# Shifted-key attention, tanh recurrence and routed expert MLPs over sorted tokens

A Trainium2 kernel in raw Bass, and a series of changes to it. Each change is traced through the code, then its result is given.

The first part runs attention over 16 chunks of 512 columns, with the PE, ACT, DVE and Pool ordered by counting semaphores. The second part walks `SLOTS`: each slot may prepare one MoE job (statistics, normalised tokens, logits, slot numbers), run the expert tiles of another, gather a third, and advance two chunks of a tanh recurrence. Each half of a slot has 32 steps; on the PE and ACT the recurrence steps, the tile pieces from `pieces_after` and the preparation steps are interleaved at fixed step numbers. The DVE computes statistics and normalisation and takes tile results, while the Pool turns statistics into mean and rstd and issues scatters and gathers. PSUM banks 6 and 7 alternate between recurrence chunks: the input term is written first and `recurrence_step` adds to it, while bank 1 is shared in turn by transposes, logit rows and recurrence outputs.

## The inputs

The reference program's inputs, by name, type and shape:

~~~text
L0_attn_a_x: float32 [16, 512, 128]
L0_attn_a_W_qkv: float32 [384, 128]
L0_attn_a_b_qkv: float32 [384]
L0_attn_a_W_out: float32 [128, 128]
L0_attn_a_b_out: float32 [128]
L0_attn_a_W_gate: float32 [128, 128]
L0_attn_a_b_gate: float32 [128]
L0_attn_a_scale_gain: float32 [11, 16]
L0_attn_a_W_qscale: float32 [11, 8]
L0_attn_a_identity_bypass: float32 [16]
L0_attn_b_A: float32 [128, 128]
L0_attn_b_B: float32 [128, 128]
L0_attn_b_C: float32 [128, 128]
L0_attn_b_gamma: float32 [128]
L0_attn_b_beta: float32 [128]
L0_ffn_Wg: float32 [8, 128]
L0_ffn_W1: float32 [8, 128, 512]
L0_ffn_b1: float32 [8, 512]
L0_ffn_W2: float32 [8, 512, 128]
L0_ffn_b2: float32 [8, 128]
~~~

## The kernel

This version passes the check below. Parts that the changes do not touch are left out, as marked.

~~~python
from collections import namedtuple
from contextlib import ExitStack
import numpy as np
import concourse.bass as bass
from concourse import mybir
F32 = mybir.dt.float32
F32R = mybir.dt.float32r
I32 = mybir.dt.int32
ACT = mybir.ActivationFunctionType
ALU = mybir.AluOpType
X_AXIS = mybir.AxisListType.X
ds = bass.ds
P = 128
NB, NT, D, H, NS, NE, NH = 16, 512, 128, 16, 11, 8, 512
HD = D // H
TILES = NB * NT // P
TT = P // NB
CT = 32
CW = CT * NB
TPC = CW // P
CHUNKS = NT // CT
Job = namedtuple("Job", "first chunks tiles slots")
def job(first, chunks):
    tiles = chunks * CW // P
    return Job(first, chunks, tiles, -(-(tiles + NE - 1) // PACK) * PACK)
PACK = 8
assert NE == 8
JOB = [job(0, 4), job(4, 4), job(8, 4), job(12, 4)] + [job(0, 4), job(4, 4), job(8, 4), job(12, 2), job(14, 2)]
JOBS, PASS1 = len(JOB), 4
CHUNKS_BEFORE = [sum(x.chunks for x in JOB[:n]) for n in range(JOBS + 1)]
TILES_BEFORE = [sum(x.tiles for x in JOB[:n]) for n in range(JOBS + 1)]
SLOTS_BEFORE = [sum(x.slots for x in JOB[:n]) for n in range(JOBS + 1)]
GT, ST = max(x.tiles for x in JOB), max(x.slots for x in JOB)
GC = GT * P // CW
HC = NH // P
RING = 8
EPS = 1e-5
D4 = [0.4829629131445341, 0.8365163037378079, 0.2241438680420134, -0.1294095225512604]
POW = [1 << m for m in range(9)]
TRI = [3 << m for m in range(8)]
PAD = 96 * NB
C_ID, C_UP, C_BLK, C_SEL = 0, 128, 256, 384
C_HM = C_SEL + 64
C_REV = C_HM + H
C_KT = C_REV + NE
C_SI = C_KT + GT
C_PW = C_SI + ST
C_KEPT = C_PW + ST
C_ESEL = C_KEPT
C_ALL = C_ESEL + 8 * P
# ... lines 51 to 67 left out
    def __init__(self, eng, sem):
        self.eng, self.sem, self.base, self.n = eng, sem, 0, 0
    def enter(self, start, i, per):
        self.base, self.n = i * per + start, 0
    def leave(self, total):
        self.base, self.n = 0, total
    def done(self, ins):
        ins.then_inc(self.sem, 1)
        self.n += 1
    def wait(self):
        self.eng.wait_ge(self.sem, self.base + self.n)
def active(i):
    last = CT * (i + 1) - 1
    g0 = [m for m in range(8) if POW[m] <= last]
    g1 = [m for m in range(8) if TRI[m] <= last]
    return g0, g1, POW[8] <= last
def products_of(i):
    g0, g1, g2 = active(i)
    return 1 + len(g0) + len(g1) + int(g2)
def pool_products(i):
    return min(4, len(active(i)[1]) - 1) + int(active(i)[2])
RANGES = [(1, 2), (2, 3), (3, 4), (4, 6), (6, 8), (8, 12), (12, CHUNKS - 1)]
for _lo, _hi in RANGES:
    assert all(active(x) == active(_lo) for x in range(_lo, _hi))
POOL_BEFORE = [sum(pool_products(x) for x in range(i)) for i in range(CHUNKS + 1)]
PRODUCTS_BEFORE = [sum(products_of(x) for x in range(i)) for i in range(CHUNKS + 1)]
def chunk_of(slot, h):
    return None if slot.pair is None else 2 * slot.pair + h
Slot = namedtuple("Slot", "tiles prep gather pair")
SLOTS = [
    Slot(None, 0, None, None),
    Slot(0, 1, None, None),
    Slot(1, 2, None, 0),
    Slot(2, 3, 1, 1),
    Slot(3, 4, 2, 2),
    Slot(4, None, 3, 3),
    Slot(None, 5, 4, 4),
    Slot(5, None, None, 5),
    Slot(None, 6, 5, 6),
    Slot(6, 7, None, 7),
    Slot(7, 8, 6, None),
    Slot(8, None, 7, None),
]
PREP_STEPS = [14 + 4 * q for q in range(GC)]
LEAD = 3
def pieces_after(n, h, k):
    lead = LEAD if h == 0 else 0
    if k < lead:
        return []
    steps, half = CT - lead, JOB[n].slots // 2
    at = range((k - lead) * 5 * half // steps, (k - lead + 1) * 5 * half // steps)
    return [(h * half + p // 5, p % 5) for p in at]
def build(nc, a, consts, out):
    with ExitStack() as ctx:
        def sb(name, shape, dt=F32):
            return ctx.enter_context(nc.sbuf_tensor(name, shape, dt))
        def sem(name):
            return ctx.enter_context(nc.semaphore(name))
        xs = [nc.dram_tensor(f"sorted_x{f}", (ST * P, D), F32, kind="Internal").ap() for f in range(2)]
        ys = [nc.dram_tensor(f"sorted_y{f}", (ST * P, D), F32, kind="Internal").ap() for f in range(2)]
        X = sb("X", [P, TILES * D])
        XN = sb("XN", [P, TILES * D])
# ... lines 130 to 135 left out
        outT = sb("outT", [P, D])
        abcT = sb("abcT", [P, 3 * D])
        qkvb = sb("qkvb", [P, 4])
        halfgb = sb("halfgb", [P, 1])
# ... lines 140 to 147 left out
        nums = sb("nums", [P, 4])
        raw = sb("raw", [P, TILES * 6])
        mean = sb("mean", [P, TILES])
        rstd = sb("rstd", [P, TILES])
        raw2 = sb("raw2", [P, TPC * 6])
        mean2 = sb("mean2", [P, TPC])
# ... lines 154 to 165 left out
        K = sb("K", [P, PAD + NB * NT])
        V = sb("V", [P, PAD + NB * NT])
# ... lines 168 to 173 left out
        NPROD, NTERM = 5, 6
# ... lines 175 to 212 left out
        bank = [ctx.enter_context(nc.psum_tensor(f"bank{j}", [P, 512], F32)) for j in range(8)]
# ... lines 214 to 222 left out
        S = {n: sem(n) for n in names}
# ... lines 224 to 229 left out
        def sl(buf, at, width):
            return buf[:, at:at + width] if isinstance(at, int) else buf[:, ds(at, width)]
        def rows(t, at, n):
            return t[at:at + n, :] if isinstance(at, int) else t[ds(at, n), :]
        def x_dram(t, g):
            v = t.rearrange("b (g t) d -> g t b d", t=TT)
            return v[g] if isinstance(g, int) else v[ds(g, 1)].rearrange("a t b d -> (a t) b d")
        def later(i):
            return not isinstance(i, int) or i > 0
        def before(i, kind):
            return PRODUCTS_BEFORE[i] if isinstance(i, int) else (i - kind) * products_of(kind) + PRODUCTS_BEFORE[kind]
        def pool_before(i, kind):
            return POOL_BEFORE[i] if isinstance(i, int) else (i - kind) * pool_products(kind) + POOL_BEFORE[kind]
# ... lines 243 to 246 left out
        def shifts_of(kind):
            g0, g1, g2 = active(kind)
            return [0] + [POW[m] for m in g0] + [TRI[m] for m in g1] + ([POW[8]] if g2 else [])
# ... lines 250 to 253 left out
        def packed_experts(eng, n):
            ws = range(SLOTS_BEFORE[n] // PACK, SLOTS_BEFORE[n + 1] // PACK)
            return [eng.value_load(te_p[:, w:w + 1], min_val=0, max_val=NE ** PACK - 1) for w in ws]
        def expert(words, s):
            return (words[s // PACK] >> (3 * (s % PACK))) & (NE - 1)
        def bc_out(v):
            return v.unsqueeze(1).broadcast_to([P, TPC, D])
# ... lines 261 to 321 left out
        def _(pool):
# ... lines 323 to 326 left out
            step.wait()
            def moments(r, mu, rs, n):
                def op(dst, x, y, o):
                    return nc.gpsimd.tensor_tensor(dst, x, y, o)
                r = r.rearrange("p (t s) -> p t s", s=6)
                m_even, q_even, m_odd, q_odd = (r[:, :, k] for k in (1, 2, 4, 5))
                total, diff, half, sq, var = (mom[:, k * GT:k * GT + n] for k in range(5))
                mhalf, phalf, inv, eps = (nums[:, k:k + 1].broadcast_to([P, n]) for k in range(4))
                op(total, m_even, m_odd, ALU.add)
                op(diff, m_even, m_odd, ALU.subtract)
                step.done(op(sq, q_even, q_odd, ALU.add))
                step.wait()
                op(mu, total, phalf, ALU.mult)
                op(half, diff, phalf, ALU.mult)
                step.done(op(var, sq, inv, ALU.mult))
                step.wait()
                op(diff, half, half, ALU.mult)
                step.done(op(total, var, eps, ALU.add))
                step.wait()
                step.done(op(var, total, diff, ALU.add))
                step.wait()
                return op(rs, var, mhalf, ALU.pow)
            MOMENTS = 4
            def statistics_of(r):
                pool.wait_ge(S["stats"], (r + 1) * GC)
                ts = slice(r * GT, (r + 1) * GT)
                moments(raw[:, r * GT * 6:(r + 1) * GT * 6], mean[:, ts], rstd[:, ts], GT).then_inc(S["rstd"], 1)
            def chunk(i, kind, nxt):
                n, base, adds = products_of(kind), before(i, kind), spread_before(i, kind)
                pool.wait_ge(S["q_ready"], i + 1)
                pool.wait_ge(S["kv_ready"], i * 2 + 2)
                if later(i):
                    pool.wait_ge(S["products_used"], base)
                for j in range(pool_products(kind)):
                    shift = shifts_of(kind)[n - pool_products(kind) + j]
                    nc.gpsimd.tensor_tensor(pool_prod[j], qT, sl(K, i * CW + (PAD - NB * shift), CW),
                                            ALU.mult).then_inc(S["pool_products"], 1)
                if later(i):
                    pool.wait_ge(S["gated"], i)
                for j in range(1, n):
                    pool.wait_ge(S["terms_ready"], base + (j + 1))
                    if j > 1:
                        pool.wait_ge(S["terms_added"], adds + (j - 1))
                    nc.gpsimd.tensor_tensor(acc, acc if j > 1 else term[0], term[j % NTERM],
                                            ALU.add).then_inc(S["terms_added"], 1)
            statistics_of(0)
            chunk(0, 0, 1)
            for lo, hi in RANGES:
                if lo < CHUNKS // GC:
                    statistics_of(lo)
                with pool.Fori(lo, hi) as i:
                    chunk(i, lo, i + 1)
            chunk(CHUNKS - 1, CHUNKS - 1, None)
            def scatter(n):
                pool.wait_ge(S["f_xn"], CHUNKS_BEFORE[n + 1])
                pool.wait_ge(S["f_slots_ready"], 2 * n + 1)
                if n < 2:
                    pool.wait_ge(S["zeros_written"], 16 * 2 * ((ST + 3) // 4))
                else:
                    pool.wait_ge(S["f_hidden"], SLOTS_BEFORE[n - 1])
                for t in range(JOB[n].tiles):
                    g = JOB[n].first * TPC + t
                    at = TILES_BEFORE[n] + t
                    nc.gpsimd.indirect_dma_start(
                        out=xs[n % 2], out_offset=bass.IndirectOffsetOnAxis(ap=slot_i[:, at:at + 1], axis=0),
                        in_=XN[:, g * D:(g + 1) * D], in_offset=None).then_inc(S["f_scattered"], 16)
            def gather(n):
                pool.wait_ge(S["f_scattered"], 16 * TILES_BEFORE[n + 1])
                for u in range(2):
                    pool.wait_ge(ys_out[u], 16 * SLOTS_BEFORE[n + 1] // 2)
                for t in range(JOB[n].tiles):
                    g = JOB[n].first * TPC + t
                    at = TILES_BEFORE[n] + t
                    nc.gpsimd.indirect_dma_start(
                        out=XN[:, g * D:(g + 1) * D], out_offset=None, in_=ys[n % 2],
                        in_offset=bass.IndirectOffsetOnAxis(ap=slot_i[:, at:at + 1], axis=0),
                    ).then_inc(S["f_gathered"], 16)
            def moments_in(c):
                pool.wait_ge(S["r_stats"], c + 1)
                moments(raw3[:], mean3[:], rstd3[:], TPC).then_inc(S["r_rstd"], 1)
            def moments_out(c):
                pool.wait_ge(S["r_stats2"], c + 1)
                moments(raw2[:], mean2[:], rstd2[:], TPC).then_inc(S["r_rstd2"], 1)
            def recurrence_moments(c):
                if c is not None:
                    if c > 0:
                        moments_out(c - 1)
                    if c + 1 < CHUNKS:
                        moments_in(c + 1)
            for slot in SLOTS:
                if slot.pair == 0:
                    gather(0)
                    moments_in(0)
                recurrence_moments(chunk_of(slot, 0))
                if slot.prep == JOBS - 1:
                    moments_out(CHUNKS - 1)
                if slot.prep is not None:
                    pool.wait_ge(S["f_stats"], CHUNKS_BEFORE[slot.prep + 1])
                    w = JOB[slot.prep].tiles
                    moments(raw[:, 0:6 * w], mean[:, 0:w], rstd[:, 0:w], w).then_inc(S["f_rstd"], 1)
                if slot.gather is not None:
                    gather(slot.gather)
                recurrence_moments(chunk_of(slot, 1))
                if slot.prep is not None:
                    scatter(slot.prep)
            gather(JOBS - 1)
        @block.scalar
        def _(act):
            def load(dst, src):
                act.dma_start(dst, src).then_inc(S["weights_in"], 16)
            for j in range(3):
                load(wload[:, j * D:(j + 1) * D], a["W_qkv"][j * D:(j + 1) * D, :])
# ... lines 439 to 516 left out
            def tokens_out(n, q):
                m = CHUNKS_BEFORE[n] + q
                act.wait_ge(S["f_xT_psum"], m + 1)
                act.wait_ge(S["f_lT_psum"], m)
                nc.scalar.activation(xnT[:], bank[1][:], ACT.Copy).then_inc(S["f_xT"], 1)
            def logits_out(n):
                act.wait_ge(S["f_lT_psum"], CHUNKS_BEFORE[n + 1])
                act.wait_ge(S["f_lg_psum"], n)
                h = 32 * JOB[n].chunks
                nc.scalar.activation(lT[0:h, :], bank[4][0:h, :], ACT.Copy).then_inc(S["f_lT"], 1)
            def turned(n, s):
# ... lines 528 to 543 left out
            def state(c, k):
                act.wait_ge(S["step_psum"], c * CT + k + 1)
                nc.scalar.activation(hid[c % 2][:, k * NB:(k + 1) * NB], bank[6 + c % 2][:, k * NB:(k + 1) * NB],
                                     ACT.Tanh).then_inc(S["h_ready"], 1)
            for slot in SLOTS:
                for h in range(2):
                    c = chunk_of(slot, h)
                    for k in range(CT):
                        if c is not None:
                            state(c, k)
                        if slot.tiles is not None:
                            if h == 0 and k == LEAD:
                                act.wait_ge(S["f_slots_ready"], 2 * slot.tiles + 2)
                                words = packed_experts(act, slot.tiles)
                                turned(slot.tiles, 0)
                            for s, part in pieces_after(slot.tiles, h, k):
                                if part == 1 and s + 1 < JOB[slot.tiles].slots:
                                    turned(slot.tiles, s + 1)
                                if part >= 3:
                                    gelu(slot.tiles, s, part - 3, words)
                        if slot.prep is not None and h == 0:
                            if k in PREP_STEPS[:JOB[slot.prep].chunks]:
                                tokens_out(slot.prep, PREP_STEPS.index(k))
                            if k == CT - 2:
                                logits_out(slot.prep)
        @block.tensor
        def _(pe):
            pe.wait_ge(S["consts_in"], 32)
            pe.wait_ge(S["weights_in"], 16 * 15)
            for j in range(8):
                nc.tensor.transpose(bank[j // 4][:, (j % 4) * P:(j % 4 + 1) * P], wload[:, j * D:(j + 1) * D], ident)
            nc.tensor.transpose(bank[2][:, 0:NE], small[0:NE, 0:D], ident[0:NE, 0:NE])
            nc.tensor.transpose(bank[2][:, 32:64], small[0:32, P:2 * P], ident[0:32, 0:32])
            nc.tensor.transpose(bank[2][:, 64:64 + NS], srows, ident[0:NS, 0:NS]).then_inc(S["wT_psum"], 1)
            pe.wait_ge(S["filled"], 1)
            pe.wait_ge(S["setup_done"], 1)
# ... lines 580 to 585 left out
            def keys_values(n, j):
                if j == 0:
                    pe.wait_ge(S["xT_ready"], n + 1)
                nc.tensor.matmul(bank[2 + j][:], projT[:, (1 + j) * D:(2 + j) * D], xnT[:],
                                 start=True, stop=True).then_inc(S["kv_psum"], 1)
            def queries(n):
                nc.tensor.matmul(bank[1][:], projT[:, 0:D], xnT[:], start=True, stop=True).then_inc(S["q_psum"], 1)
            def logits(n):
                pe.wait_ge(S["q_ready"], n + 1)
                pe.wait_ge(S["kv_ready"], n * 2 + 2)
                w = H * NS
                for c in range(TPC):
                    dst = bank[2 + c // 2][:, (c % 2) * w:(c % 2 + 1) * w]
                    nc.tensor.matmul(dst, qT[:, c * P:(c + 1) * P], mqs[:], start=True, stop=False)
                    last = nc.tensor.matmul(dst, ones[0:1, :], prow[:], start=False, stop=True)
                last.then_inc(S["logits"], 1)
            def weight_rows(n, first, end):
                pe.wait_ge(S["weights_ready"], n + 1)
                for c in range(first, end):
                    cs = slice(c * P, (c + 1) * P)
                    nc.tensor.transpose(bank[2][:, cs], w01[0][:, cs], ident)
                    nc.tensor.transpose(bank[3][:, cs], w01[1][:, cs], ident)
                    last = nc.tensor.transpose(bank[0][0:H, cs], w8[:, c * H:(c + 1) * H], ident)
                if end == TPC:
                    last.then_inc(S["rows_psum"], 1)
            def output(n):
                pe.wait_ge(S["gated"], n + 1)
                for c in range(TPC):
                    cs = slice(c * D, (c + 1) * D)
                    nc.tensor.matmul(bank[0][:, cs], att[:, c * P:(c + 1) * P], outT[:], start=True, stop=False)
                    last = nc.tensor.matmul(bank[0][:, cs], ones[0:1, :], brow[0:1, 0:D], start=False, stop=True)
                last.then_inc(S["y_psum"], 1)
            sel = [cst[:, C_SEL + 32 * s:C_SEL + 32 * s + 32] for s in range(2)]
            def chunk(i, kind, nxt):
# ... lines 620 to 623 left out
                pe.wait_ge(S["products_ready"], vector_before(i, kind) + 1)
                nc.tensor.matmul(bank[6][:], blkw[:], prod[0], start=True, stop=True).then_inc(S["products_used"], 1)
                pe.wait_ge(S["rows_ready"], i * 3 + 3)
                nc.tensor.matmul(bank[1][:], projT[:, 3 * D:4 * D], xnT[:], start=True, stop=True).then_inc(S["gate_psum"], 1)
                count = [0]
                mine = products_of(kind) - pool_products(kind)
# ... lines 630 to 653 left out
                if g2:
                    product = next_product()
                    pe.wait_ge(S["a0_ready"], i + 1)
                    nc.tensor.matmul(bank[4][0:32, :], sel[0], product, start=True,
                                     stop=True).then_inc(S["products_used"], 1)
                j = 0
                for g, ms in enumerate((g0, g1, [0] if g2 else [])):
                    if ms and g < 2:
                        pe.wait_ge(S[f"a{g}_low"], i + 1)
                    for k, m in enumerate(ms):
# ... lines 664 to 667 left out
                        if g == 2:
                            pe.wait_ge(S["a2_ready"], i + (1 - g2_first))
                            nc.tensor.matmul(bank[6 + j % 2][:], lhs[0:H, :].bitcast(F32), af[0][0:H, :], start=True,
                                             stop=True).then_inc(S["spread_ready"], 1)
                            continue
                        nc.tensor.matmul(bank[6 + j % 2][:], lhs, ah[g][:], start=True, stop=False)
                        nc.tensor.matmul(bank[6 + j % 2][:], lhs, al[g][:], start=False, stop=True).then_inc(
                            S["spread_ready"], 1)
                        if nxt is not None and (g, k) == (0, 0):
# ... lines 677 to 695 left out
            def columns(v, at):
                for c in range(TPC):
                    last = nc.tensor.transpose(v[:, c * P:(c + 1) * P], XN[:, at + c * D:at + (c + 1) * D], ident)
                return last
            def prep_columns(n, q):
                m = CHUNKS_BEFORE[n] + q
                pe.wait_ge(S["f_xn"], m + 1)
                pe.wait_ge(S["f_xT"], m)
                columns(bank[1], (JOB[n].first + q) * CW).then_inc(S["f_xT_psum"], 1)
            def prep_logits(n, q):
                pe.wait_ge(S["f_xT"], CHUNKS_BEFORE[n] + q + 1)
                if q == 0:
                    pe.wait_ge(S["f_slots_ready"], 2 * n)
                nc.tensor.matmul(bank[4][32 * q:32 * q + 32, :], wgT[:], xnT[:], start=True,
                                 stop=True).then_inc(S["f_lT_psum"], 1)
            def logit_rows(n):
                pe.wait_ge(S["f_lT"], n + 1)
                h = 32 * JOB[n].chunks
                for c in range(TPC):
                    last = nc.tensor.transpose(bank[1][:, c * P:c * P + h], lT[0:h, c * P:(c + 1) * P], ident[0:h, 0:h])
                last.then_inc(S["f_lg_psum"], 1)
            def counts(n):
                w = JOB[n].tiles * NE
                pe.wait_ge(S["f_onehot"], n + 1)
                nc.tensor.matmul(bank[4][:, 0:w], cst[:, C_UP:C_UP + P], oh[:, 0:w], start=True, stop=True)
                nc.tensor.matmul(bank[4][:, w:2 * w], ones[:], oh[:, 0:w], start=True, stop=True).then_inc(S["f_counts"], 1)
            def turn(n, s):
                pe.wait_ge(xs_in[s % RING], 16 * (SLOTS_BEFORE[n] // RING + s // RING + 1))
                pe.wait_ge(S["f_turned"], SLOTS_BEFORE[n] + s)
                nc.tensor.transpose(bank[0][:, 0:P], xsb[s % RING], ident).then_inc(S["f_transposed"], 1)
            def hidden(n, s, half):
# ... lines 727 to 732 left out
                for c in (2 * half, 2 * half + 1):
                    last = nc.tensor.matmul(bank[2 + u][:, c * P:(c + 1) * P], w1b[s % RING][:, c * P:(c + 1) * P],
                                            xTb[u], start=True, stop=True)
                if half:
                    last.then_inc(S["f_hidden"], 1)
            def result(n, s, half, words):
# ... lines 739 to 743 left out
                for c in (2 * half, 2 * half + 1):
                    last = nc.tensor.matmul(bank[5][:, 0:D], hT[u][:, c * P:(c + 1) * P],
                                            w2[:, ds(e * (HC * D) + c * D, D)], start=(c == 0), stop=(c == HC - 1),
                                            skip_group_check=True)
                if half:
                    last.then_inc(S["f_y_psum"], 1)
            def piece(n, s, part, words):
                if part == 0 and s + 1 < JOB[n].slots:
                    turn(n, s + 1)
                if part in (1, 2):
                    hidden(n, s, part - 1)
                if part in (3, 4) and s > 0:
                    result(n, s - 1, part - 3, words)
            def recurrence_columns(c):
                pe.wait_ge(S["r_xn"], c + 1)
                if c > 1:
                    pe.wait_ge(S["r_stats2"], c - 1)
                columns(bank[1], c * CW).then_inc(S["r_xT_psum"], 1)
            def recurrence_inputs(c):
                pe.wait_ge(S["r_xT"], c + 1)
                nc.tensor.matmul(bank[6 + c % 2][:], abcT[:, D:2 * D], xrT, start=True, stop=True,
                                 skip_group_check=True).then_inc(S["r_xb"], 1)
            def recurrence_output(c):
                u = c % 2
                for k in range(TPC):
                    last = nc.tensor.matmul(bank[1][:, k * D:(k + 1) * D], hid[u][:, k * P:(k + 1) * P],
                                            abcT[:, 2 * D:3 * D], start=True, stop=True)
                last.then_inc(S["r_y"], 1)
            def recurrence_step(c, k):
                u = c % 2
                prev = hid[u][:, (k - 1) * NB:k * NB] if k else hid[1 - u][:, CW - NB:CW]
                pe.wait_ge(S["h_ready"], c * CT + k + 1)
                for q in range(4):
                    last = nc.tensor.matmul(bank[6 + u][32 * q:32 * q + 32, k * NB:(k + 1) * NB],
                                            abcT[:, 32 * q:32 * q + 32], prev, start=False, stop=True,
                                            skip_group_check=True)
                last.then_inc(S["step_psum"], 1)
            pe.wait_ge(S["w2_in"], 32)
            for slot in SLOTS:
                if slot.pair == 0:
                    recurrence_columns(0)
                    recurrence_inputs(0)
                for h in range(2):
                    c = chunk_of(slot, h)
                    for k in range(CT):
                        if c is not None:
                            recurrence_step(c, k)
                            if k == 2 and c > 0:
                                if h == 1 and slot.prep is not None:
                                    pe.wait_ge(S["f_lg"], slot.prep + 1)
                                recurrence_output(c - 1)
                            if k == 10 and c + 1 < CHUNKS:
                                recurrence_columns(c + 1)
                            if k == 20 and c + 1 < CHUNKS:
                                recurrence_inputs(c + 1)
                        if slot.tiles is not None:
                            if h == 0 and k == LEAD:
                                pe.wait_ge(S["f_slots_ready"], 2 * slot.tiles + 2)
                                words = packed_experts(pe, slot.tiles)
                                turn(slot.tiles, 0)
                            for s, part in pieces_after(slot.tiles, h, k):
                                piece(slot.tiles, s, part, words)
                        if slot.prep is not None and h == 0:
                            if k == PREP_STEPS[0] and c is not None:
                                pe.wait_ge(S["r_xT"], c + 2)
                            if k == PREP_STEPS[0] and slot.prep == JOBS - 1:
                                pe.wait_ge(S["r_stats2"], CHUNKS)
                            if k in PREP_STEPS[:JOB[slot.prep].chunks]:
                                prep_columns(slot.prep, PREP_STEPS.index(k))
                            if k - 2 in PREP_STEPS[:JOB[slot.prep].chunks]:
                                prep_logits(slot.prep, PREP_STEPS.index(k - 2))
                            if k == CT - 1:
                                logit_rows(slot.prep)
                        if slot.prep is not None and h == 1 and k == 4:
                            counts(slot.prep)
                if slot.tiles is not None:
                    for half in range(2):
                        result(slot.tiles, JOB[slot.tiles].slots - 1, half, words)
                if slot.pair == CHUNKS // 2 - 1:
                    pe.wait_ge(S["h_ready"], CHUNKS * CT + 1)
                    recurrence_output(CHUNKS - 1)
        @block.vector
        def _(dve):
            V_ = nc.vector
            step = Steps(dve, S["dve_step"])
            V_.memset(zero[:], 0.0)
# ... lines 830 to 850 left out
            V_.tensor_scalar(outT[:], bank[1][:, 0:D], 0.5, None, ALU.mult)
            V_.tensor_copy(abcT[:], bank[1][:, D:4 * D])
            step.wait()
            V_.tensor_copy(wgT[:, 0:NE], bank[2][:, 0:NE])
            V_.tensor_copy(b1T[:], bank[2][:, 32:64]).then_inc(S["setup_done"], 1)
            dve.wait_ge(S["setup_done"], 1)
            def statistics(src, raw_of, ready):
                for c in range(TPC):
                    last = V_.bn_stats(raw_of(c), src(c))
                last.then_inc(ready, 1)
            def stats(r):
                for n in range(r * GC, (r + 1) * GC):
                    dve.wait_ge(x_in[n % 4], 16 * TPC * (n // 4 + 1))
                    statistics(lambda c: X[:, n * CW + c * D:n * CW + (c + 1) * D],
# ... lines 865 to 912 left out
            STEPS = 3
            def chunk(i, kind, nxt):
# ... lines 915 to 966 left out
                for j in range(1, n):
                    make_term(j)
                    if later(i) and j == 5:
                        residual(i - 1)
                    if nxt is not None:
# ... lines 972 to 977 left out
            stats(0)
            dve.wait_ge(S["rstd"], 1)
            normalise(0)
            shift_logits(0)
# ... lines 982 to 984 left out
            for lo, hi in RANGES:
                start = step.n
                if lo < CHUNKS // GC:
                    stats(lo)
                    dve.wait_ge(S["rstd"], lo + 1)
                with dve.Fori(lo, hi) as i:
                    step.enter(start, i - lo, STEPS)
# ... lines 992 to 997 left out
            dve.wait_ge(S["resid"], CHUNKS)
            def normalised(chunk, t, mu, rs, ready):
                for c in range(TPC):
                    at = chunk * CW + c * D
                    last = V_.tensor_scalar(XN[:, at:at + D], X[:, at:at + D], mu[:, t + c:t + c + 1],
                                            rs[:, t + c:t + c + 1], ALU.subtract, ALU.mult)
                last.then_inc(ready, 1)
            def prep_stats(n, q):
                at = (JOB[n].first + q) * CW
                statistics(lambda c: X[:, at + c * D:at + (c + 1) * D],
                           lambda c: raw[:, 6 * (q * TPC + c):6 * (q * TPC + c + 1)], S["f_stats"])
            def prep_normalise(n, q):
                dve.wait_ge(S["f_rstd"], n + 1)
                normalised(JOB[n].first + q, q * TPC, mean, rstd, S["f_xn"])
            def v3(t):
                return t.rearrange("p (g e) -> p g e", e=NE)
            def choose(n):
                g, w = JOB[n].tiles, JOB[n].tiles * NE
                full = [P, g, NE]
                lg_, tmp_, m_ = v3(lg[:, 0:w]), v3(tmp[:, 0:w]), m64[:, 0:g]
                rev = cst[:, C_REV:C_REV + NE].unsqueeze(1).broadcast_to(full)
                dve.wait_ge(S["f_lg_psum"], n + 1)
                V_.tensor_copy(lg[:, 0:w].rearrange("p (q c e) -> p q c e", c=TPC, e=NE),
                               bank[1][:].rearrange("p (c q e) -> p q c e", q=4, e=32)[:, 0:JOB[n].chunks, :, 0:NE]
                               ).then_inc(S["f_lg"], 1)
                dve.wait_ge(S["f_lg"], n + 1)
                step.done(V_.tensor_reduce(m_, lg_, X_AXIS, ALU.max))
                step.wait()
                step.done(V_.tensor_tensor(tmp_, lg_, m_.unsqueeze(2).broadcast_to(full), ALU.is_equal))
                step.wait()
                step.done(V_.tensor_tensor(tmp_, tmp_, rev, ALU.mult))
                step.wait()
                step.done(V_.tensor_reduce(m_, tmp_, X_AXIS, ALU.max))
                step.wait()
                V_.tensor_tensor(v3(oh[:, 0:w]), tmp_, m_.unsqueeze(2).broadcast_to(full), ALU.is_equal).then_inc(
                    S["f_onehot"], 1)
            def experts_tiles(n):
                g, w = JOB[n].tiles, JOB[n].tiles * NE
                dve.wait_ge(S["f_onehot"], n + 1)
                dve.wait_ge(S["f_counts"], n + 1)
                tot = v3(bank[4][:, w:2 * w])
                inc3, tmp3 = (t[:, 0:w].rearrange("p (e g) -> p e g", e=NE) for t in (incl, tmp))
                for e in range(NE):
                    last = V_.tensor_tensor_scan(inc3[:, e, :], ones[:, 0:g], tot[:, :, e], 0.0, ALU.mult, ALU.add)
                step.done(last)
                step.wait()
                kt = cst[:, C_KT:C_KT + g].unsqueeze(1).broadcast_to([P, NE, g])
                step.done(V_.tensor_tensor(tmp3, inc3[:, :, g - 1:g].broadcast_to([P, NE, g]), kt, ALU.is_gt))
                step.wait()
                step.done(V_.tensor_reduce(ntl, tmp3, X_AXIS, ALU.add))
                step.wait()
                step.done(V_.tensor_tensor_scan(ctl, ones[:, 0:NE], ntl, 0.0, ALU.mult, ALU.add))
                step.wait()
                step.done(V_.tensor_tensor(bas, ctl, ntl, ALU.subtract))
            def token_slots(n):
                g, w = JOB[n].tiles, JOB[n].tiles * NE
                full = [P, g, NE]
                tmp_ = v3(tmp[:, 0:w])
                step.wait()
                step.done(V_.tensor_tensor(tmp_, incl[:, 0:w].rearrange("p (e g) -> p g e", e=NE), v3(bank[4][:, w:2 * w]),
                                           ALU.subtract))
                step.wait()
                step.done(V_.tensor_tensor(tmp_, tmp_, v3(bank[4][:, 0:w]), ALU.add))
                step.wait()
                step.done(V_.scalar_tensor_tensor(out=tmp_, in0=bas.unsqueeze(1).broadcast_to(full), scalar=float(P),
                                                  in1=tmp_, op0=ALU.mult, op1=ALU.add))
                step.wait()
                step.done(V_.tensor_tensor(tmp_, tmp_, v3(oh[:, 0:w]), ALU.mult))
                step.wait()
                step.done(V_.tensor_reduce(slotf[:, 0:g], tmp_, X_AXIS, ALU.add))
                step.wait()
                V_.tensor_copy(slot_i[:, TILES_BEFORE[n]:TILES_BEFORE[n + 1]], slotf[:, 0:g]).then_inc(
                    S["f_slots_ready"], 1)
            def tile_experts(n):
                k, w = JOB[n].slots, JOB[n].slots // PACK
                t3v, dims = t3[0:1, 0:k * (NE - 1)].rearrange("p (s e) -> p s e", e=NE - 1), [1, k, NE - 1]
                step.done(V_.tensor_tensor(t3v, cst[0:1, C_SI:C_SI + k].unsqueeze(2).broadcast_to(dims),
                                           ctl[0:1, 0:NE - 1].unsqueeze(1).broadcast_to(dims), ALU.is_ge))
                step.wait()
                step.done(V_.tensor_reduce(tef[0:1, 0:k], t3v, X_AXIS, ALU.add))
                step.wait()
                V_.tensor_copy(te_i[:, SLOTS_BEFORE[n]:SLOTS_BEFORE[n + 1]], tef[0:1, 0:k])
                step.done(V_.tensor_tensor(t3[0:1, 0:k], tef[0:1, 0:k], cst[0:1, C_PW:C_PW + k], ALU.mult))
                step.wait()
                step.done(V_.tensor_reduce(tef[0:1, 0:w], t3[0:1, 0:k].rearrange("p (w k) -> p w k", k=PACK),
                                           X_AXIS, ALU.add))
                step.wait()
                V_.tensor_copy(te_p[:, SLOTS_BEFORE[n] // PACK:SLOTS_BEFORE[n + 1] // PACK], tef[0:1, 0:w]).then_inc(
                    S["f_slots_ready"], 1)
# ... lines 1087 to 1099 left out
            def in_stats(c):
                at = c * CW
                statistics(lambda k: X[:, at + k * D:at + (k + 1) * D], lambda k: raw3[:, 6 * k:6 * k + 6], S["r_stats"])
            def in_normalise(c):
                dve.wait_ge(S["r_rstd"], c + 1)
                normalised(c, 0, mean3, rstd3, S["r_xn"])
            def in_columns(c):
                dve.wait_ge(S["r_xT_psum"], c + 1)
                if c:
                    dve.wait_ge(S["r_xb"], c)
                V_.tensor_copy(xrT, bank[1][:]).then_inc(S["r_xT"], 1)
            def out_stats(c):
                dve.wait_ge(S["r_y"], c + 1)
                dve.wait_ge(S["r_xn"], c + 1)
                if c:
                    dve.wait_ge(S["r_out"], c)
                step.done(V_.tensor_tensor(res, XN[:, c * CW:(c + 1) * CW], bank[1][:], ALU.add))
                step.wait()
                statistics(lambda k: res[:, k * D:(k + 1) * D], lambda k: raw2[:, 6 * k:6 * k + 6], S["r_stats2"])
            def out_residual(c):
                dve.wait_ge(S["r_rstd2"], c + 1)
                for k in range(TPC):
                    last = V_.tensor_scalar(res[:, k * D:(k + 1) * D], res[:, k * D:(k + 1) * D],
                                            mean2[:, k:k + 1], rstd2[:, k:k + 1], ALU.subtract, ALU.mult)
                step.done(last)
                step.wait()
                r3 = res.rearrange("p (c d) -> p c d", d=D)
                step.done(V_.tensor_tensor(r3, r3, bc_out(brow[:, D:2 * D]), ALU.mult))
                step.wait()
                step.done(V_.tensor_tensor(r3, r3, bc_out(brow[:, 2 * D:3 * D]), ALU.add))
                step.wait()
                at = c * CW
                V_.tensor_tensor(X[:, at:at + CW], X[:, at:at + CW], res, ALU.add).then_inc(S["r_out"], 1)
            dve.wait_ge(S["w2_in"], 32)
            V_.memset(hid[1][:, CW - NB:CW], 0.0).then_inc(S["h_ready"], 1)
            for slot in SLOTS:
                if slot.pair == 0:
                    add_results(0)
                    in_stats(0)
                    in_normalise(0)
                    in_columns(0)
                for h in range(2):
                    c, n = chunk_of(slot, h), slot.prep if h == 0 else None
                    chunks = 0 if n is None else JOB[n].chunks
                    tiles = iter(())
                    if slot.tiles is not None:
                        half = JOB[slot.tiles].slots // 2
                        tiles = iter(range(half - 1) if h == 0 else range(half - 1, 2 * half))
                    def results(count):
                        for _ in range(count):
                            s = next(tiles, None)
                            if s is not None:
                                result(slot.tiles, s, words)
                    early = chunks if n is None or n < PASS1 else chunks - 1
                    if slot.tiles is not None and h == 0:
                        dve.wait_ge(S["f_slots_ready"], 2 * slot.tiles + 2)
                        words = packed_experts(dve, slot.tiles)
                    if h == 1 and slot.prep is not None:
                        choose(slot.prep)
                    if c is not None and c > 0:
                        out_stats(c - 1)
                    if c is not None and c + 1 < CHUNKS:
                        in_stats(c + 1)
                    for q in range(early):
                        prep_stats(n, q)
                    if n == JOBS - 1:
                        out_stats(CHUNKS - 1)
                        out_residual(CHUNKS - 1)
                        dve.wait_ge(S["r_out"], CHUNKS)
                    results(1)
                    if c is not None and c > 0:
                        out_residual(c - 1)
                        dve.wait_ge(S["r_out"], c)
                    for q in range(early, chunks):
                        prep_stats(n, q)
                    if c is not None and c + 1 < CHUNKS:
                        in_normalise(c + 1)
                    results(1)
                    if h == 1 and slot.prep is not None:
                        experts_tiles(slot.prep)
                        results(1)
                        token_slots(slot.prep)
                        results(1)
                        tile_experts(slot.prep)
                        results(1)
                    if c is not None and c + 1 < CHUNKS:
                        in_columns(c + 1)
                    for q in range(chunks):
                        prep_normalise(n, q)
                        results(1)
                    results(ST)
                    if h == 0 and slot.gather is not None:
                        add_results(slot.gather)
            add_results(JOBS - 1)
_ARGS = {
    "x": "L0_attn_a_x", "W_qkv": "L0_attn_a_W_qkv", "b_qkv": "L0_attn_a_b_qkv", "W_out": "L0_attn_a_W_out",
    "b_out": "L0_attn_a_b_out", "W_gate": "L0_attn_a_W_gate", "b_gate": "L0_attn_a_b_gate",
# ... lines 1197 to 1201 left out
def kernel(**inputs):
# ... lines 1203 to 1206 left out
    for short, name in _ARGS.items():
        arr = np.ascontiguousarray(inputs[name])
        arrays[f"in_{short}"] = arr
        args[short] = nc.dram_tensor(f"in_{short}", arr.shape, mybir.dt.from_np(arr.dtype), kind="ExternalInput").ap()
    arrays["in_consts"] = constants()
    consts = nc.dram_tensor("in_consts", (P, C_ALL), F32, kind="ExternalInput").ap()
    out = nc.dram_tensor("out_x", (NB, NT, D), F32, kind="ExternalOutput").ap()
    build(nc, args, consts, out)
    r = _run(nc, [arrays], core_ids=[0])
    return r.results[0]["out_x"]
~~~

## The check

Each version is built for the chip and then run in the instruction-level simulator with its race detector on. The run must end, and the outputs must be finite and agree with the reference within bounds. A version can fail by a data race (a PSUM bank conflict among them), a semaphore race, a deadlock, NaN or inf, wrong values, a read of memory that it has not written, or a refusal by the build. The simulator fills memory that was never written with NaN and refuses most reads of bytes that still belong to an earlier tile.

## Change 1, to the kernel above

~~~diff
--- before.py
+++ after.py
@@ -91,6 +91,9 @@
     assert all(active(x) == active(_lo) for x in range(_lo, _hi))
 POOL_BEFORE = [sum(pool_products(x) for x in range(i)) for i in range(CHUNKS + 1)]
 PRODUCTS_BEFORE = [sum(products_of(x) for x in range(i)) for i in range(CHUNKS + 1)]
+def stats_parts(n):
+    chunks = JOB[n].chunks
+    return [(0, chunks)] if n < PASS1 else [(0, chunks - 1), (chunks - 1, chunks)]
 def chunk_of(slot, h):
     return None if slot.pair is None else 2 * slot.pair + h
 Slot = namedtuple("Slot", "tiles prep gather pair")
@@ -421,9 +424,11 @@
                 if slot.prep == JOBS - 1:
                     moments_out(CHUNKS - 1)
                 if slot.prep is not None:
-                    pool.wait_ge(S["f_stats"], CHUNKS_BEFORE[slot.prep + 1])
-                    w = JOB[slot.prep].tiles
-                    moments(raw[:, 0:6 * w], mean[:, 0:w], rstd[:, 0:w], w).then_inc(S["f_rstd"], 1)
+                    for first, end in stats_parts(slot.prep):
+                        pool.wait_ge(S["f_stats"], CHUNKS_BEFORE[slot.prep] + end)
+                        ts = slice(first * TPC, end * TPC)
+                        moments(raw[:, 6 * first * TPC:6 * end * TPC], mean[:, ts], rstd[:, ts],
+                                (end - first) * TPC).then_inc(S["f_rstd"], end - first)
                 if slot.gather is not None:
                     gather(slot.gather)
                 recurrence_moments(chunk_of(slot, 1))
@@ -564,7 +569,7 @@
                         if slot.prep is not None and h == 0:
                             if k in PREP_STEPS[:JOB[slot.prep].chunks]:
                                 tokens_out(slot.prep, PREP_STEPS.index(k))
-                            if k == CT - 2:
+                            if k == CT - 4:
                                 logits_out(slot.prep)
         @block.tensor
         def _(pe):
@@ -812,9 +817,9 @@
                                 prep_columns(slot.prep, PREP_STEPS.index(k))
                             if k - 2 in PREP_STEPS[:JOB[slot.prep].chunks]:
                                 prep_logits(slot.prep, PREP_STEPS.index(k - 2))
-                            if k == CT - 1:
+                            if k == CT - 2:
                                 logit_rows(slot.prep)
-                        if slot.prep is not None and h == 1 and k == 4:
+                        if slot.prep is not None and h == 1 and k == 6:
                             counts(slot.prep)
                 if slot.tiles is not None:
                     for half in range(2):
@@ -1007,7 +1012,7 @@
                 statistics(lambda c: X[:, at + c * D:at + (c + 1) * D],
                            lambda c: raw[:, 6 * (q * TPC + c):6 * (q * TPC + c + 1)], S["f_stats"])
             def prep_normalise(n, q):
-                dve.wait_ge(S["f_rstd"], n + 1)
+                dve.wait_ge(S["f_rstd"], CHUNKS_BEFORE[n] + q + 1)
                 normalised(JOB[n].first + q, q * TPC, mean, rstd, S["f_xn"])
             def v3(t):
                 return t.rearrange("p (g e) -> p g e", e=NE)
~~~

The change splits the Pool's moments for later jobs into two parts, counts f_rstd in chunks, and shifts the steps of logits_out, logit_rows and counts. Two things are to be checked: whether each f_rstd threshold in prep_normalise is reached only after that chunk's mean and rstd are written, and whether the new steps keep prep_logits, logits_out, logit_rows and counts free of a circular wait.

`stats_parts` gives one part for jobs 0 to 3 and two from job 4 on. Each part adds `end - first`, so f_rstd stands at `CHUNKS_BEFORE[n]` when job n begins. Job 4's first part lifts it from 16 to 19, which admits q = 0 to 2; q = 3 needs 20, which only the second part gives. The parts write from column `first * TPC`, matching the reads at `q * TPC`. The increment sits on the rstd write, after a `step.wait()` on the `var` operation that follows the mean write. `recurrence_moments`, or `moments_out(CHUNKS - 1)` for the last job, posts r_rstd2 before these waits, so the late `prep_stats` can arrive.

`PREP_STEPS` ends at 26, so the last `prep_logits` is in PE step 28. Its recurrence step needs ACT's states only up to 27, while `logits_out` follows ACT's state 28. `logit_rows` at step 30 then finds f_lT coming from ACT step 28. `counts` at step 6 waits for f_onehot, posted by `choose` at the head of the DVE's half. Of the PE's steps `out_stats` needs only step 2, and f_counts is awaited later. No wait points behind itself.

Verdict: it passes the check.

Result: the version passed the check.

## Change 2, on top of change 1

~~~diff
--- before.py
+++ after.py
@@ -111,8 +111,8 @@
     Slot(7, 8, 6, None),
     Slot(8, None, 7, None),
 ]
-PREP_STEPS = [14 + 4 * q for q in range(GC)]
-LEAD = 3
+PREP_STEPS = [16 + 3 * q for q in range(GC)]
+LEAD = 6
 def pieces_after(n, h, k):
     lead = LEAD if h == 0 else 0
     if k < lead:
@@ -412,10 +412,10 @@
                 moments(raw2[:], mean2[:], rstd2[:], TPC).then_inc(S["r_rstd2"], 1)
             def recurrence_moments(c):
                 if c is not None:
+                    if c + 1 < CHUNKS:
+                        moments_in(c + 1)
                     if c > 0:
                         moments_out(c - 1)
-                    if c + 1 < CHUNKS:
-                        moments_in(c + 1)
             for slot in SLOTS:
                 if slot.pair == 0:
                     gather(0)
@@ -764,10 +764,14 @@
                 if c > 1:
                     pe.wait_ge(S["r_stats2"], c - 1)
                 columns(bank[1], c * CW).then_inc(S["r_xT_psum"], 1)
-            def recurrence_inputs(c):
+            def recurrence_inputs(c, quarters):
                 pe.wait_ge(S["r_xT"], c + 1)
-                nc.tensor.matmul(bank[6 + c % 2][:], abcT[:, D:2 * D], xrT, start=True, stop=True,
-                                 skip_group_check=True).then_inc(S["r_xb"], 1)
+                for q in quarters:
+                    cs = slice(q * P, (q + 1) * P)
+                    last = nc.tensor.matmul(bank[6 + c % 2][:, cs], abcT[:, D:2 * D], xrT[:, cs], start=(q == 0),
+                                            stop=True, skip_group_check=True)
+                if 3 in quarters:
+                    last.then_inc(S["r_xb"], 1)
             def recurrence_output(c):
                 u = c % 2
                 for k in range(TPC):
@@ -787,7 +791,7 @@
             for slot in SLOTS:
                 if slot.pair == 0:
                     recurrence_columns(0)
-                    recurrence_inputs(0)
+                    recurrence_inputs(0, range(4))
                 for h in range(2):
                     c = chunk_of(slot, h)
                     for k in range(CT):
@@ -797,10 +801,10 @@
                                 if h == 1 and slot.prep is not None:
                                     pe.wait_ge(S["f_lg"], slot.prep + 1)
                                 recurrence_output(c - 1)
-                            if k == 10 and c + 1 < CHUNKS:
+                            if k == 13 and c + 1 < CHUNKS:
                                 recurrence_columns(c + 1)
-                            if k == 20 and c + 1 < CHUNKS:
-                                recurrence_inputs(c + 1)
+                            if 18 <= k < 22 and c + 1 < CHUNKS:
+                                recurrence_inputs(c + 1, [k - 18])
                         if slot.tiles is not None:
                             if h == 0 and k == LEAD:
                                 pe.wait_ge(S["f_slots_ready"], 2 * slot.tiles + 2)
@@ -1161,24 +1165,28 @@
                         words = packed_experts(dve, slot.tiles)
                     if h == 1 and slot.prep is not None:
                         choose(slot.prep)
-                    if c is not None and c > 0:
-                        out_stats(c - 1)
+                        results(1)
                     if c is not None and c + 1 < CHUNKS:
                         in_stats(c + 1)
                     for q in range(early):
                         prep_stats(n, q)
+                    if c is not None and c > 0:
+                        out_stats(c - 1)
                     if n == JOBS - 1:
                         out_stats(CHUNKS - 1)
                         out_residual(CHUNKS - 1)
                         dve.wait_ge(S["r_out"], CHUNKS)
-                    results(1)
+                    if h == 1:
+                        results(1)
+                    if c is not None and c + 1 < CHUNKS:
+                        in_normalise(c + 1)
+                    if h == 1:
+                        results(1)
                     if c is not None and c > 0:
                         out_residual(c - 1)
                         dve.wait_ge(S["r_out"], c)
                     for q in range(early, chunks):
                         prep_stats(n, q)
-                    if c is not None and c + 1 < CHUNKS:
-                        in_normalise(c + 1)
                     results(1)
                     if h == 1 and slot.prep is not None:
                         experts_tiles(slot.prep)
@@ -1186,6 +1194,7 @@
                         token_slots(slot.prep)
                         results(1)
                         tile_experts(slot.prep)
+                    else:
                         results(1)
                     if c is not None and c + 1 < CHUNKS:
                         in_columns(c + 1)
~~~

The change splits recurrence_inputs into four quarter matmuls, moves PE steps and LEAD, and reorders moments, in_normalise, out_stats and results. Two things are to be checked: whether the PE issues every piece that results needs before in_columns ahead of its r_xT wait at step 18, and whether all four quarters of bank[6 + c % 2] keep their written bits set for recurrence_step.

A job of 24 slots has 60 pieces per half, spread over 26 steps when h = 0 and 32 when h = 1; parts 3 and 4 of slot s issue the PE's result s - 1. With h = 0 the DVE takes results 0 and 1 before `in_columns`; result 1 is pieces 13 and 14, issued at step 12. With h = 1 and a prep job it takes six, 11 to 16; result 16 is pieces 28 and 29, issued at step 15. `recurrence_columns` at step 13 needs r_xn, posted after results 11 and 12, whose pieces end at step 5. All precede step 18, and step 16 in h = 0. The Pool's in-then-out order matches the DVE's.

Quarter 0 has `start=True`; the Trainium skill's PSUM page says this clears the bits of the whole bank on the quadrants written. Quarters 1 to 3 find clear bits, overwrite 128 columns each and set them. Steps 18 to 21 of chunk c accumulate in the other bank, so nothing clears these. All 512 columns are set when `recurrence_step` adds, and r_xb rises once, with quarter 3.

Verdict: it passes the check.

Result: the version passed the check.

## Change 3, on top of change 2

~~~diff
--- before.py
+++ after.py
@@ -768,7 +768,7 @@
                 pe.wait_ge(S["r_xT"], c + 1)
                 for q in quarters:
                     cs = slice(q * P, (q + 1) * P)
-                    last = nc.tensor.matmul(bank[6 + c % 2][:, cs], abcT[:, D:2 * D], xrT[:, cs], start=(q == 0),
+                    last = nc.tensor.matmul(bank[6 + c % 2][:, cs], abcT[:, D:2 * D], xrT[:, cs], start=True,
                                             stop=True, skip_group_check=True)
                 if 3 in quarters:
                     last.then_inc(S["r_xb"], 1)
~~~

The change makes each of the four quarter matmuls in recurrence_inputs issue with start=True, where only the first did. Two things are to be checked: whether the written bits of all four quarters of bank[6 + c % 2] are still set when recurrence_step adds with start=False, and whether the bank cleared at steps 18 to 21 is never the one the running chunk accumulates in.

Each quarter matmul writes 128 columns of `bank[6 + c % 2]` on all 128 partitions. The Trainium skill's PSUM page says that a matmul with the first flag clears the written bits of the whole 2 KiB bank on the quadrants it writes, leaves the data, and sets bits only on its own columns. With `start=True` on every quarter, quarter 1 clears the bits of quarter 0, and so on. After quarter 3 only columns 384 to 511 are set.

`recurrence_step(c, k)` writes columns `k * NB` to `(k + 1) * NB` with `start=False`. For k = 0 to 23 these lie below column 384, where the bits are clear, so the matmul overwrites the input term instead of adding to it. Only k = 24 to 31 add.

The quarters at steps 18 to 21 go to the bank of chunk c + 1, while chunk c accumulates in the other one, so the running sums are not disturbed and that place holds. No wait changes either. ACT's `Tanh` receives 24 of every 32 states without their input, and the output values are wrong.

Verdict: it gives wrong values.

Result: the version gave wrong values.

~~~text
output 0 (16, 512, 128): relative error 1.279e-01 (under 2e-2 is asked for); farthest at (8, 387, 78): -0.2838898301124573 for -2.3884143829345703
~~~

## Change 4, on top of change 1

~~~diff
--- before.py
+++ after.py
@@ -817,9 +817,9 @@
                                 prep_columns(slot.prep, PREP_STEPS.index(k))
                             if k - 2 in PREP_STEPS[:JOB[slot.prep].chunks]:
                                 prep_logits(slot.prep, PREP_STEPS.index(k - 2))
-                            if k == CT - 2:
+                            if k == CT - 1:
                                 logit_rows(slot.prep)
-                        if slot.prep is not None and h == 1 and k == 6:
+                        if slot.prep is not None and h == 1 and k == 4:
                             counts(slot.prep)
                 if slot.tiles is not None:
                     for half in range(2):
@@ -1012,7 +1012,7 @@
                 statistics(lambda c: X[:, at + c * D:at + (c + 1) * D],
                            lambda c: raw[:, 6 * (q * TPC + c):6 * (q * TPC + c + 1)], S["f_stats"])
             def prep_normalise(n, q):
-                dve.wait_ge(S["f_rstd"], CHUNKS_BEFORE[n] + q + 1)
+                dve.wait_ge(S["f_rstd"], n + 1)
                 normalised(JOB[n].first + q, q * TPC, mean, rstd, S["f_xn"])
             def v3(t):
                 return t.rearrange("p (g e) -> p g e", e=NE)
@@ -1161,17 +1161,23 @@
                         words = packed_experts(dve, slot.tiles)
                     if h == 1 and slot.prep is not None:
                         choose(slot.prep)
-                    if c is not None and c > 0:
-                        out_stats(c - 1)
+                        results(1)
                     if c is not None and c + 1 < CHUNKS:
                         in_stats(c + 1)
                     for q in range(early):
                         prep_stats(n, q)
+                    if c is not None and c > 0:
+                        out_stats(c - 1)
                     if n == JOBS - 1:
                         out_stats(CHUNKS - 1)
                         out_residual(CHUNKS - 1)
                         dve.wait_ge(S["r_out"], CHUNKS)
-                    results(1)
+                    if h == 1:
+                        results(1)
+                    if c is not None and c + 1 < CHUNKS:
+                        in_normalise(c + 1)
+                    if h == 1:
+                        results(1)
                     if c is not None and c > 0:
                         out_residual(c - 1)
                         dve.wait_ge(S["r_out"], c)
~~~

The change restores the former steps of logit_rows and counts and the n + 1 wait in prep_normalise, moves out_stats, and adds an earlier in_normalise beside the later one. Two things are to be checked: whether f_rstd at n + 1 implies that job n's mean and rstd are written, and whether r_xn rises once per chunk, as recurrence_columns and out_stats count it.

The Pool still ends each part with `.then_inc(S["f_rstd"], end - first)`, so job 0 alone raises f_rstd to 4. `prep_normalise(1, 0)` now waits for n + 1 = 2, which job 0 has already given. In `Slot(0, 1, None, None)` the DVE posts job 1's f_stats and goes on to that read of mean; the one `results` call between concerns job 0, whose scatter the Pool issued earlier. The Pool starts job 1's moments only at f_stats >= 8 and then writes mean columns 0 to 15 with `op(mu, total, phalf, ALU.mult)`. Nothing orders the DVE's read of mean for chunk 4 after that write: a data race, and on a chip job 0's mean may be used.

The half with c = 0 calls `in_normalise(1)` twice with no DVE operation between. r_xn goes from 1 to 3, the same XN columns are written twice unordered, and the threshold 3 of `recurrence_columns(2)` is met too early. This second fault lies in `Slot(1, 2, None, 0)`, one slot later, so the race on mean is met first.

Verdict: it fails with a data race.

Result: the version failed with a data race.

~~~text
RaceCondition: Single-core race (core 0)
READ(mean) without proper synchronization with prior op WRITE(mean) which is Pool instruction #385, but this READ is only synchronized with Pool instructions through #365.
Prior Instruction I-5527 :  PL TensorTensor wait:S[pool_step]>=22 out=[dt.float32@mean_set:[[64, 128], [1, 16]]] in=[dt.float32@mom_set:[[80, 128], [1, 16]], dt.float32@nums_set+1:[[4, 128], [0, 16]]] op=AluOpType.mult 
[cut]
~~~

## Change 5, on top of change 2

~~~diff
--- before.py
+++ after.py
@@ -1187,6 +1187,8 @@
                         dve.wait_ge(S["r_out"], c)
                     for q in range(early, chunks):
                         prep_stats(n, q)
+                    if c is not None and c + 1 < CHUNKS:
+                        in_normalise(c + 1)
                     results(1)
                     if h == 1 and slot.prep is not None:
                         experts_tiles(slot.prep)
@@ -1194,7 +1196,6 @@
                         token_slots(slot.prep)
                         results(1)
                         tile_experts(slot.prep)
-                    else:
                         results(1)
                     if c is not None and c + 1 < CHUNKS:
                         in_columns(c + 1)
~~~

The change adds an in_normalise(c + 1) after the late prep_stats, keeping the earlier call, and moves a results(1) from the else branch to follow tile_experts. Two things are to be checked: whether r_xn rises once per chunk with XN unwritten while recurrence_columns reads it, and whether the PE issues every piece that results needs before in_columns ahead of its r_xT wait.

r_xn stands at 1 after `in_normalise(0)`. In the half with c = 0 the DVE calls `in_normalise(1)`, skips `out_residual(c - 1)`, finds `range(early, chunks)` empty since n = 2 is below `PASS1`, and calls `in_normalise(1)` again. Both calls write XN columns 512 to 1023. The wait between them, r_rstd >= 2, was raised from `in_stats(1)` and covers none of the first call's writes, so the second write of XN is a data race. The bytes are equal, but r_xn is now 3, so the threshold of `recurrence_columns(2)` is met before chunk 2 is normalised.

With h = 1 and a prep job, seven results now precede `in_columns`: 11 to 17 for 24 slots. Result 17 is pieces 33 and 34, which `pieces_after` places at step 18. There the PE first waits in `recurrence_inputs(c + 1, [0])` for r_xT, which `in_columns(c + 1)` raises only after result 17. That circle is a second fault, a deadlock, but it first closes at c = 1, after the XN race at c = 0.

Verdict: it fails with a data race.

Result: the version failed with a data race.

~~~text
RaceCondition: Single-core race (core 0)
WRITE(XN) without proper synchronization with prior op WRITE(XN) which is DVE instruction #1051, but this WRITE is only synchronized with DVE instructions through #1034.
Prior Instruction I-32982 : DVE TensorScalarPtr wait:S[r_rstd]>=2 out=[dt.float32@XN_set+512:[[8192, 128], [1, 128]]] in=[dt.float32@X_set+512:[[8192, 128], [1, 128]], dt.float32@mean3_set:[[4, 128], [1, 1]], dt.float32@rstd3_set:[[4, 128], [1, 1]]] op0=AluOpType.subtract reverse0=False op1=AluOpType.mult reverse1=False apply_transpose=False is_tensor_scalar_addr=False is_scalar_tensor_tensor=False is_tensor_tensor_scan=False negate_second_output=False 
[cut]
~~~
